# A change to a kernel

A Trainium2 kernel in raw Bass. Each change is traced through the code before it is run; then its result is given, and at the end why.

## The inputs

The reference program's inputs, by name, type and shape:

~~~text
r_price: float32 [2048]
r_x_cat: int32 [26, 2048]
L0_rec_emb_tables: float32 [26, 12500, 64]
L0_rec_Wp: float32 [1, 64]
L0_rec_bp: float32 [64]
L0_rec_W1: float32 [64, 128]
L0_rec_b1: float32 [128]
L0_rec_W2: float32 [128, 64]
L0_rec_b2: float32 [64]
L0_rec_Wt1: float32 [415, 256]
L0_rec_bt1: float32 [256]
L0_rec_Wt2: float32 [256, 1]
L0_rec_bt2: float32 [1]
~~~

## The kernel

This version passes the check below.

~~~python
from contextlib import ExitStack
import concourse.bass as bass
from concourse import mybir
FIELDS, VOCAB, BATCH, D = 26, 12500, 2048, 64
BM1, BM2, TM1 = 128, 64, 256
P = 128
TILES = BATCH // P
SLOTS = FIELDS + 1
PAD = 32
QUAD = 32
GROUP = P // QUAD
HALF = P // 2
UNITS = 4
UNIT = P // UNITS
SIDE = UNIT // 2
COLS = FIELDS // UNITS
SHARED = UNITS * COLS
GROUPS = HALF // GROUP
ROUNDS = 2
RG = GROUPS // ROUNDS
SLABS = -(-SLOTS // GROUP)
BANK = 512
CHUNKS = [(0, 14), (14, 26)]
NC = len(CHUNKS)
LAST = TILES - 1
PAIR = 2 * COLS + 1
UNIT_COLS = [[PAIR * (n // 2) + (COLS + 1) * (n % 2) + g for g in range(COLS + 1 - n % 2)] for n in range(UNITS)]
LATE = 3 * UNIT
EARLY = 2 * P - LATE
FINE_ROUNDS = UNITS
FINE_RG = GROUPS // FINE_ROUNDS
BATCHES = [(0, 4), (4, 8), (8, 12), (12, 14), (14, 16)]
DENSE = BATCH // BANK
WIDE = 4
BUFFERS = 1
SP_FIELD, ACT_FIELD = FIELDS - 1, FIELDS - 2
SP_TILES = (2, 4, 5, 7, 8, 10, 11, 13, 14)
ACT_TILES = (2, 4, 6, 8, 10, 12)
ROW_TILES = SP_TILES + ACT_TILES
PAIRS = sorted(set(ROW_TILES))
REGS = 32
FIRST_ROWS, AFTER_FIRST_CHUNK, AFTER_CHUNKS, AFTER_ROUND = 24, 32, 12, (12, 8)
ROW_BYTES = 4 * D
WARM = (0, 0, 4, 4)
NPAIR = SLOTS * (SLOTS - 1) // 2
ROW = FIELDS * D
WP, BP, B1, B2, BT1, WT2, BT2 = 0, 1, 2, 3, 4, 6, 8
CONSTS = 9
def rec_kernel(nc, price, x_cat, x_rows, table, consts, w1, w2, wt1_pairs, wt1_dense, out):
    fp32, i32, u32, u8 = mybir.dt.float32, mybir.dt.int32, mybir.dt.uint32, mybir.dt.uint8
    ALU, ACT = mybir.AluOpType, mybir.ActivationFunctionType
    with ExitStack() as ctx:
        def sb(name, shape, dt=fp32):
            return ctx.enter_context(nc.sbuf_tensor(name, shape, dt))
        def pb(name, shape):
            return ctx.enter_context(nc.psum_tensor(name, shape, fp32))
        def sem(name):
            return ctx.enter_context(nc.semaphore(name))
        raw_idx = sb("raw_idx", [P, TILES * FIELDS], i32)
        field_base = sb("field_base", [P, FIELDS], i32)
        wrap = sb("wrap", [P, TILES * FIELDS])
        wrapped = sb("wrapped", [P, TILES * FIELDS])
        clamped = sb("clamped", [P, TILES * FIELDS])
        row_idx = sb("row_idx", [P, TILES * FIELDS], u32)
        gathered = sb("gathered", [P, BUFFERS * ROW])
        by_row = len(ROW_TILES) * P
        by_row_raw = sb("by_row_raw", [1, by_row], i32)
        by_row_wrap, by_row_wrapped = sb("by_row_wrap", [1, by_row]), sb("by_row_wrapped", [1, by_row])
        by_row_clamped = sb("by_row_clamped", [1, by_row])
        by_row_at = sb("by_row_at", [1, by_row], i32)
        pairs_of = sb("pairs_of", [P, len(PAIRS) * 2 * D])
        feats = sb("feats", [P, HALF, PAD])
        gram = sb("gram", [P, 2 * SLABS * WIDE * P])
        ident = sb("ident", [P, P])
        price_bc = sb("price_bc", [P, BATCH])
        dense = sb("dense", [D, BANK])
        hidden = sb("hidden", [BM1, BANK])
        dense_out = sb("dense_out", [BM2, BATCH])
        top = [sb(f"top{m}", [P, WIDE * P]) for m in range(2)]
        scores = sb("scores", [1, BATCH])
        consts_sb = sb("consts_sb", [P, CONSTS])
        w1_sb, w2_sb = sb("w1_sb", [D, BM1]), sb("w2_sb", [BM1, BM2])
        wt1p_sb, wt1d_sb = sb("wt1p_sb", [P, SLABS * TM1]), sb("wt1d_sb", [BM2, TM1])
        def const(col, part=slice(0, P)):
            return consts_sb[part, col:col + 1]
        ps_gram = pb("ps_gram", [P, 4 * BANK])
        ps_trans = pb("ps_trans", [P, 2 * BANK])
        ps_mlp = [pb(f"ps_mlp{i}", [P, BANK]) for i in range(2)]
        first_idx_loaded = sem("first_idx_loaded")
        idx_loaded = sem("idx_loaded")
        by_row_loaded = sem("by_row_loaded")
        sp_rows_made = sem("sp_rows_made")
        act_rows_made = sem("act_rows_made")
        sp_fetched = [sem(f"sp_fetched{n}") for n in range(len(SP_TILES))]
        act_fetched = [sem(f"act_fetched{n}") for n in range(len(ACT_TILES))]
        base_made = sem("base_made")
        idx_step = sem("idx_step")
        rows_made = sem("rows_made")
        small_loaded = sem("small_loaded")
        price_loaded = sem("price_loaded")
        pairs_loaded = sem("pairs_loaded")
        ident_zeroed = sem("ident_zeroed")
        ident_made = sem("ident_made")
        feats_zeroed = sem("feats_zeroed")
        chunk_gathered = [sem(f"chunk_gathered{c}") for c in range(NC)]
        unit_gathered = [sem(f"unit_gathered{n}") for n in range(UNITS)]
        chunk_transposed = [sem(f"chunk_transposed{c}") for c in range(NC)]
        unit_transposed = sem("unit_transposed")
        trans_evac_dve = sem("trans_evac_dve")
        trans_evac_act = sem("trans_evac_act")
        dense_made = sem("dense_made")
        dense_slot_set = sem("dense_slot_set")
        hidden_summed = sem("hidden_summed")
        hidden_made = sem("hidden_made")
        dense_out_summed = sem("dense_out_summed")
        dense_out_made = sem("dense_out_made")
        gram_done = sem("gram_done")
        gram_evac_dve = sem("gram_evac_dve")
        gram_evac_act = sem("gram_evac_act")
        top_summed = [sem(f"top_summed{m}") for m in range(2)]
        top_made = [sem(f"top_made{m}") for m in range(2)]
        score_summed = sem("score_summed")
        score_stored = sem("score_stored")
        out_written = sem("out_written")
        rows = table.rearrange("f v d -> (f v) d")
        table_bytes = table.rearrange("f v d -> (f v d)").bitcast(u8).rearrange("(o n) -> o n", o=1)
        gram_to = gram[:, :].rearrange("p (w j n h g s) -> p w n h g j s", w=2, j=SLABS, n=WIDE, h=2, g=GROUPS, s=GROUP)
        gram_from = ps_gram[:, :].rearrange("p (h g s j c) -> p h g s j c", h=2, g=RG, s=GROUP, j=PAD // GROUP, c=GROUP)
        gram_unit = gram[:, :].rearrange("p (w j n u h g s) -> p w n u h g j s", w=2, j=SLABS, n=WIDE, u=UNITS, h=2,
                                         g=FINE_RG, s=GROUP)
        fine_from = ps_gram[:, :].rearrange("p (r h g s j c) -> p r h g s j c", r=2, h=2, g=FINE_RG, s=GROUP,
                                            j=PAD // GROUP, c=GROUP)
        def by_gpsimd(t, f):
            return not (f == SP_FIELD and t in SP_TILES or f == ACT_FIELD and t in ACT_TILES)
        def gathers_before(c, t):
            return sum(by_gpsimd(s, f) for s in range(t) for f in range(*CHUNKS[c]))
        def field_at(t, f, n):
            if t in PAIRS and f >= ACT_FIELD:
                at = (2 * PAIRS.index(t) + f - ACT_FIELD) * D
                return pairs_of[:, at:at + n * D]
            at = ((t % BUFFERS) * FIELDS + f) * D
            return gathered[:, at:at + n * D]
        def fetch_rows(eng, name, t, f, at, p0, n, done):
            row_of = [eng.alloc_register(f"{name}_{t}_{p0 + k}") for k in range(n)]
            eng.load(row_of, by_row_at[:, at + p0:at + p0 + n])
            for k in range(n):
                row = eng.snap(row_of[k], min_val=0, max_val=(FIELDS * VOCAB - 1) * ROW_BYTES, donate=True)
                eng.dma_start(field_at(t, f, 1)[p0 + k:p0 + k + 1, :].bitcast(u8), table_bytes[:, bass.ds(row, ROW_BYTES)])\
                    .then_inc(done, 16)
        batch_of = {t: n for n, (a, b) in enumerate(BATCHES) for t in range(a, b)}
        def width(n):
            return (BATCHES[n][1] - BATCHES[n][0]) * P
        def rounds_before(t):
            return ROUNDS * min(t, LAST - 1) + FINE_ROUNDS * max(t - LAST + 1, 0)
        def evacuate_gram(copy, t, r, quads):
            n = batch_of[t]
            w, k = n % 2, t - BATCHES[n][0]
            for s in quads:
                for c in range(GROUP):
                    to, part = slice(QUAD * c, QUAD * (c + 1)), slice(QUAD * s, QUAD * (s + 1))
                    if t == LAST:
                        last = copy(gram_unit[to, w, k, r, :, :, :, s], fine_from[part, r % 2, :, :, s, 0:SLABS, c])
                    elif t == LAST - 1:
                        last = copy(gram_to[to, w, k, :, FINE_RG * r:FINE_RG * (r + 1), :, s],
                                    fine_from[part, r % 2, :, :, s, 0:SLABS, c])
                    else:
                        last = copy(gram_to[to, w, k, :, RG * r:RG * (r + 1), :, s], gram_from[part, :, :, s, 0:SLABS, c])
            return last
        def evacuate_chunk(copy, c, q):
            f0, f1 = CHUNKS[c]
            n = (f1 - f0) // 2
            src = ps_trans[:, 0:n * P].rearrange("p (k h b) -> p h b k", k=n, h=2)
            for h in range(2):
                last = copy(feats[D * h:D * (h + 1), :, 1 + f0 + q:f1 + q:2], src[D * q:D * (q + 1), h, :, :])
            return last
        def evacuate_unit(copy, n, kk):
            src = ps_trans[D * kk:D * (kk + 1), BANK * (n % 2):BANK * (n % 2) + COLS // 2 * P]
            src = src.rearrange("p (m q h b) -> p h m q b", m=COLS // 2, q=UNITS, h=2)
            for h in range(2):
                dst = feats[D * h:D * (h + 1), SIDE * n:SIDE * (n + 1), 1:1 + SHARED]
                dst = dst.rearrange("p b (m k q) -> p k m q b", m=COLS // 2, k=2, q=UNITS)
                last = copy(dst[:, kk], src[:, h])
            return last
        def evacuate_shared(copy, n):
            at = BANK * (n % 2) + COLS // 2 * P
            src = ps_trans[0:D, at:at + P].rearrange("p (w e h b) -> p h w e b", w=2, e=2, h=2)
            for h in range(2):
                dst = feats[D * h:D * (h + 1), SIDE * n:SIDE * (n + 2), SLOTS - 2:SLOTS]
                last = copy(dst.rearrange("p (w b) e -> p w e b", w=2), src[:, h])
            return last
        last_batch = batch_of[LAST]
        def last_part(m, late):
            if not late:
                return slice(0, EARLY), ps_mlp[m][:, 0:EARLY]
            return slice(EARLY, 2 * P), ps_trans[:, BANK * m:BANK * m + LATE]
        block = ctx.enter_context(nc.Block())
        @block.sync
        def _(sp):
            sp.dma_start(raw_idx[:, 0:FIELDS], x_cat[:, 0:FIELDS]).then_inc(first_idx_loaded, 16)
            sp.dma_start(raw_idx[:, FIELDS:], x_cat[:, FIELDS:]).then_inc(idx_loaded, 16)
            sp.dma_start(by_row_raw[:, :], x_rows).then_inc(by_row_loaded, 16)
            sp.dma_start(price_bc[:, :], price.rearrange("(o b) -> o b", o=1).to_broadcast([P, BATCH])).then_inc(price_loaded, 16)
            sp.dma_start(wt1p_sb[:, :], wt1_pairs).then_inc(pairs_loaded, 16)
            for n, t in enumerate(SP_TILES):
                sp.wait_ge(sp_rows_made, 1 if n == 0 else 2)
                for p0 in range(0, P, REGS):
                    fetch_rows(sp, "sp_row", t, SP_FIELD, n * P, p0, REGS, sp_fetched[n])
            for late in range(2):
                part = slice(BATCH - LATE, BATCH) if late else slice(0, BATCH - LATE)
                sp.wait_ge(score_stored, len(BATCHES) + late)
                sp.dma_start(out.rearrange("(o b) -> o b", o=1)[:, part], scores[:, part]).then_inc(out_written, 16)
            sp.wait_ge(out_written, 16 * 2)
        @block.gpsimd
        def _(pool):
            pool.iota(field_base[:, :], pattern=[[VOCAB, FIELDS]], base=0, channel_multiplier=0).then_inc(base_made, 1)
            pool.memset(ident[:, :], 0.0).then_inc(ident_zeroed, 1)
            pool.wait_ge(ident_zeroed, 1)
            pool.affine_select(out=ident[:, :], in_=ident[:, :], compare_op=ALU.not_equal, fill=1.0,
                               base=0, pattern=[[-1, P]], channel_multiplier=1).then_inc(ident_made, 1)
            def gather(t, f, done):
                at = t * FIELDS + f
                pool.indirect_dma_start(out=field_at(t, f, 1), out_offset=None, in_=rows,
                                        in_offset=bass.IndirectOffsetOnAxis(ap=row_idx[:, at:at + 1], axis=0))\
                    .then_inc(done, 16)
            for t in range(LAST):
                if t == 0:
                    pool.wait_ge(rows_made, 1)
                else:
                    pool.wait_ge(rows_made, 2)
                for c, (f0, f1) in enumerate(CHUNKS):
                    if t > 0:
                        pool.wait_ge(chunk_gathered[c], 16 * gathers_before(c, t))
                    if t > 0:
                        pool.wait_ge(chunk_transposed[c], t)
                    for f in range(f0, f1):
                        if by_gpsimd(t, f):
                            gather(t, f, chunk_gathered[c])
            pool.wait_ge(rows_made, 2 + 3 * UNITS)
            pool.wait_ge(chunk_transposed[0], LAST)
            for n in range(UNITS):
                if n == 2:
                    pool.wait_ge(chunk_transposed[1], LAST)
                for col in UNIT_COLS[n]:
                    gather(LAST, col, unit_gathered[n])
        @block.scalar
        def _(act):
            act.dma_start(consts_sb[:, :], consts).then_inc(small_loaded, 16)
            act.dma_start(w1_sb[:, :], w1).then_inc(small_loaded, 16)
            act.dma_start(w2_sb[:, :], w2).then_inc(small_loaded, 16)
            act.dma_start(wt1d_sb[:, :], wt1_dense).then_inc(small_loaded, 16)
            act.wait_ge(small_loaded, 16 * 4)
            act.wait_ge(price_loaded, 16)
            act.wait_ge(feats_zeroed, 1)
            def dense_features(dst, part, first, n):
                return nc.scalar.activation(dst, price_bc[part, first:first + n], ACT.Identity,
                                            bias=const(BP, part), scale=const(WP, part))
            issued = [0]
            def fetch_some(n):
                if issued[0] == 0:
                    act.wait_ge(act_rows_made, 1)
                while n > 0 and issued[0] < len(ACT_TILES) * P:
                    k, p0 = divmod(issued[0], P)
                    now = min(n, P - p0, REGS)
                    fetch_rows(act, "act_row", ACT_TILES[k], ACT_FIELD, (len(SP_TILES) + k) * P, p0, now, act_fetched[k])
                    issued[0] += now
                    n -= now
            def odd_fields(c, t):
                act.wait_ge(chunk_transposed[c], t + 1)
                evacuate_chunk(nc.scalar.copy, c, 1).then_inc(trans_evac_act, 1)
            def odd_unit(n):
                act.wait_ge(unit_transposed, n + 1)
                evacuate_unit(nc.scalar.copy, n, 1).then_inc(trans_evac_act, 1)
            def gram_round(r, t):
                act.wait_ge(gram_done, rounds_before(t) + r + 1)
                evacuate_gram(nc.scalar.copy, t, r, (2, 3)).then_inc(gram_evac_act, 1)
            def dense_slots(t):
                if t < LAST:
                    dense_features(feats[0:D, :, 0], slice(0, D), t * P, HALF).then_inc(dense_slot_set, 1)
                    dense_features(feats[D:P, :, 0], slice(D, P), t * P + HALF, HALF).then_inc(dense_slot_set, 1)
                    return
                for h in range(2):
                    part = slice(D * h, D * (h + 1))
                    prices = price_bc[part, t * P:(t + 1) * P].rearrange("p (n h k) -> p h n k", n=UNITS, h=2)[:, h]
                    nc.scalar.activation(feats[part, :, 0].rearrange("p (n k) -> p n k", n=UNITS), prices, ACT.Identity,
                                         bias=const(BP, part), scale=const(WP, part)).then_inc(dense_slot_set, 1)
            def dense_batch(k):
                dense_features(dense[:, :], slice(0, D), k * BANK, BANK).then_inc(dense_made, 1)
            def hidden_relu(k):
                act.wait_ge(hidden_summed, k + 1)
                nc.scalar.activation(hidden[:, :], ps_mlp[0][:, :], ACT.Relu, bias=const(B1)).then_inc(hidden_made, 1)
            def dense_out_relu(k):
                act.wait_ge(dense_out_summed, k + 1)
                nc.scalar.activation(dense_out[:, k * BANK:(k + 1) * BANK], ps_mlp[1][0:BM2, :], ACT.Relu,
                                     bias=const(B2, slice(0, BM2))).then_inc(dense_out_made, 1)
            def top_relu(n):
                act.wait_ge(top_summed[0], n + 1)
                nc.scalar.activation(top[0][:, 0:width(n)], ps_mlp[0][:, 0:width(n)], ACT.Relu, bias=const(BT1))\
                    .then_inc(top_made[0], 1)
            def part_relu(late):
                part, sums = last_part(0, late)
                act.wait_ge(top_summed[0], last_batch + 1 + late)
                nc.scalar.activation(top[0][:, part], sums, ACT.Relu, bias=const(BT1)).then_inc(top_made[0], 1)
            def store_scores(n):
                act.wait_ge(score_summed, n + 1)
                nc.scalar.activation(scores[:, BATCHES[n][0] * P:BATCHES[n][1] * P], ps_mlp[0][0:1, 0:width(n)],
                                     ACT.Identity, bias=const(BT2, slice(0, 1))).then_inc(score_stored, 1)
            def store_part(late):
                part, _ = last_part(0, late)
                first = BATCHES[last_batch][0] * P
                act.wait_ge(score_summed, last_batch + 1 + late)
                nc.scalar.activation(scores[:, first + part.start:first + part.stop],
                                     ps_mlp[late][0:1, 0:part.stop - part.start],
                                     ACT.Identity, bias=const(BT2, slice(0, 1))).then_inc(score_stored, 1)
            fetch_some(FIRST_ROWS)
            for t in range(LAST):
                n = batch_of[t]
                first = t == BATCHES[n][0] and n > 0
                odd_fields(0, t)
                dense_slots(t)
                if t < DENSE:
                    dense_batch(t)
                if first:
                    top_relu(n - 1)
                fetch_some(AFTER_FIRST_CHUNK)
                odd_fields(1, t)
                if t < DENSE:
                    hidden_relu(t)
                if first:
                    store_scores(n - 1)
                fetch_some(AFTER_CHUNKS)
                for r in range(ROUNDS if t < LAST - 1 else FINE_ROUNDS):
                    gram_round(r, t)
                    if r < ROUNDS:
                        fetch_some(AFTER_ROUND[r])
                if t < DENSE:
                    dense_out_relu(t)
            t = LAST
            dense_slots(t)
            odd_unit(0)
            gram_round(0, t)
            odd_unit(1)
            part_relu(0)
            gram_round(1, t)
            odd_unit(2)
            gram_round(2, t)
            store_part(0)
            odd_unit(3)
            gram_round(3, t)
            part_relu(1)
            store_part(1)
        @block.vector
        def _(dve):
            steps = [0]
            def step(instruction):
                instruction.then_inc(idx_step, 1)
                steps[0] += 1
                dve.wait_ge(idx_step, steps[0])
            def clamp(a, b):
                step(nc.vector.tensor_scalar(wrap[:, a:b], raw_idx[:, a:b], 0.0, float(VOCAB), ALU.is_lt, ALU.mult))
                step(nc.vector.tensor_tensor(wrapped[:, a:b], wrap[:, a:b], raw_idx[:, a:b], ALU.add))
                step(nc.vector.tensor_scalar(clamped[:, a:b], wrapped[:, a:b], 0.0, float(VOCAB - 1), ALU.max, ALU.min))
            dve.wait_ge(first_idx_loaded, 16)
            clamp(0, FIELDS)
            dve.wait_ge(base_made, 1)
            nc.vector.tensor_tensor(row_idx[:, 0:FIELDS], clamped[:, 0:FIELDS], field_base[:, :], ALU.add)\
                .then_inc(rows_made, 1)
            def row_addresses(a, b, field, made):
                step(nc.vector.tensor_scalar(by_row_wrap[:, a:b], by_row_raw[:, a:b], 0.0, float(VOCAB), ALU.is_lt, ALU.mult))
                step(nc.vector.tensor_tensor(by_row_wrapped[:, a:b], by_row_wrap[:, a:b], by_row_raw[:, a:b], ALU.add))
                step(nc.vector.tensor_scalar(by_row_clamped[:, a:b], by_row_wrapped[:, a:b], 0.0, float(VOCAB - 1),
                                             ALU.max, ALU.min))
                nc.vector.tensor_scalar(by_row_at[:, a:b], by_row_clamped[:, a:b], float(field * VOCAB), float(ROW_BYTES),
                                        ALU.add, ALU.mult).then_inc(made, 1)
            dve.wait_ge(by_row_loaded, 16)
            row_addresses(0, P, SP_FIELD, sp_rows_made)
            dve.wait_ge(idx_loaded, 16)
            clamp(FIELDS, TILES * FIELDS)
            a, b, e = FIELDS, (TILES - 1) * FIELDS, TILES * FIELDS
            nc.vector.tensor_tensor(row_idx[:, a:b].rearrange("p (t f) -> p t f", f=FIELDS),
                                    clamped[:, a:b].rearrange("p (t f) -> p t f", f=FIELDS),
                                    field_base[:, :].rearrange("p (o f) -> p o f", o=1)
                                    .to_broadcast([P, TILES - 2, FIELDS]), ALU.add).then_inc(rows_made, 1)
            for q in range(UNITS):
                part = slice(UNIT * q, UNIT * (q + 1))
                to = row_idx[part, b:e].rearrange("p (k c) -> p k c", c=PAIR)
                from_ = clamped[part, b:e].rearrange("p (k c) -> p k c", c=PAIR)
                base = field_base[part, 0:SHARED].rearrange("p (o g q) -> p q o g", o=1, q=UNITS)[:, q]
                for c in (0, COLS + 1):
                    nc.vector.tensor_tensor(to[:, :, c:c + COLS], from_[:, :, c:c + COLS],
                                            base.to_broadcast([UNIT, 2, COLS]), ALU.add).then_inc(rows_made, 1)
                nc.vector.tensor_tensor(to[:, :, COLS], from_[:, :, COLS],
                                        field_base[part, SHARED + q % 2:SHARED + q % 2 + 1].to_broadcast([UNIT, 2]),
                                        ALU.add).then_inc(rows_made, 1)
            row_addresses(len(SP_TILES) * P, by_row, ACT_FIELD, act_rows_made)
            row_addresses(P, len(SP_TILES) * P, SP_FIELD, sp_rows_made)
            nc.vector.memset(feats[:, :, :], 0.0).then_inc(feats_zeroed, 1)
            dve.wait_ge(feats_zeroed, 1)
            dve.wait_ge(small_loaded, 16 * 4)
            def even_fields(c, t):
                dve.wait_ge(chunk_transposed[c], t + 1)
                evacuate_chunk(nc.vector.tensor_copy, c, 0).then_inc(trans_evac_dve, 1)
            def even_unit(n):
                dve.wait_ge(unit_transposed, n + 1)
                if n % 2 == 0:
                    evacuate_shared(nc.vector.tensor_copy, n)
                evacuate_unit(nc.vector.tensor_copy, n, 0).then_inc(trans_evac_dve, 1)
            def gram_round(r, t):
                dve.wait_ge(gram_done, rounds_before(t) + r + 1)
                evacuate_gram(nc.vector.tensor_copy, t, r, (0, 1)).then_inc(gram_evac_dve, 1)
            def top_relu(n):
                dve.wait_ge(top_summed[1], n + 1)
                nc.vector.tensor_scalar(top[1][:, 0:width(n)], ps_mlp[1][:, 0:width(n)], const(BT1 + 1), 0.0,
                                        ALU.add, ALU.max).then_inc(top_made[1], 1)
            def part_relu(late):
                part, sums = last_part(1, late)
                dve.wait_ge(top_summed[1], last_batch + 1 + late)
                nc.vector.tensor_scalar(top[1][:, part], sums, const(BT1 + 1), 0.0, ALU.add, ALU.max)\
                    .then_inc(top_made[1], 1)
            for t in range(LAST):
                n = batch_of[t]
                even_fields(0, t)
                if t == BATCHES[n][0] and n > 0:
                    top_relu(n - 1)
                even_fields(1, t)
                for r in range(ROUNDS if t < LAST - 1 else FINE_ROUNDS):
                    gram_round(r, t)
            t = LAST
            for n in range(UNITS):
                even_unit(n)
                gram_round(n, t)
                if n == 1:
                    part_relu(0)
            part_relu(1)
        @block.tensor
        def _(pe):
            pe.wait_ge(ident_made, 1)
            pe.wait_ge(small_loaded, 16 * 4)
            pe.wait_ge(pairs_loaded, 16)
            def keep_warm(place, bank):
                if place > 0:
                    for _ in range(WARM[place - 1]):
                        nc.tensor.matmul(ps_trans[:, BANK * bank:BANK * bank + TM1], ident[:, :], wt1p_sb[:, 0:TM1],
                                         start=True, stop=True)
            def wait_trans_evac(n):
                if n > 0:
                    pe.wait_ge(trans_evac_dve, n)
                    pe.wait_ge(trans_evac_act, n)
            def wait_gram_evac(n):
                if n > 0:
                    pe.wait_ge(gram_evac_dve, n)
                    pe.wait_ge(gram_evac_act, n)
            def transpose_fields(t, f0, f1, to):
                for k in range((f1 - f0) // 2):
                    f = f0 + 2 * k
                    last = nc.tensor.transpose(ps_trans[:, to + k * P:to + (k + 1) * P], field_at(t, f, 2), ident[:, :])
                return last
            def transpose_chunk(t, c):
                f0, f1 = CHUNKS[c]
                wait_trans_evac(NC * t + c)
                pe.wait_ge(chunk_gathered[c], 16 * gathers_before(c, t + 1))
                if t in SP_TILES and f1 > SP_FIELD:
                    pe.wait_ge(sp_fetched[SP_TILES.index(t)], 16 * P)
                if t in ACT_TILES and f1 > ACT_FIELD:
                    pe.wait_ge(act_fetched[ACT_TILES.index(t)], 16 * P)
                transpose_fields(t, f0, f1, 0).then_inc(chunk_transposed[c], 1)
            def transpose_unit(n):
                wait_trans_evac(NC * LAST + max(n - 1, 0))
                keep_warm(n, n % 2)
                pe.wait_ge(unit_gathered[n], 16 * len(UNIT_COLS[n]))
                base = (LAST % BUFFERS) * ROW
                for m in range(COLS // 2):
                    at, to = base + UNIT_COLS[n][2 * m] * D, BANK * (n % 2) + m * P
                    last = nc.tensor.transpose(ps_trans[:, to:to + P], gathered[:, at:at + 2 * D], ident[:, :])
                if n % 2 == 0:
                    at, to = base + UNIT_COLS[n][COLS] * D, BANK * (n % 2) + COLS // 2 * P
                    last = nc.tensor.transpose(ps_trans[0:D, to:to + P], gathered[:, at:at + D], ident[:, :])
                last.then_inc(unit_transposed, 1)
            def hidden_layer(k):
                pe.wait_ge(dense_made, k + 1)
                if k > 0:
                    pe.wait_ge(hidden_made, k)
                nc.tensor.matmul(ps_mlp[0][:, :], w1_sb[:, :], dense[:, :], start=True, stop=True).then_inc(hidden_summed, 1)
            def dense_out_layer(k):
                pe.wait_ge(hidden_made, k + 1)
                if k > 0:
                    pe.wait_ge(dense_out_made, k)
                nc.tensor.matmul(ps_mlp[1][0:BM2, :], w2_sb[:, :], hidden[:, :], start=True, stop=True)\
                    .then_inc(dense_out_summed, 1)
            def gram_matmuls(first, groups, to, apart):
                for g in range(groups):
                    for h in range(2):
                        at = (first + g) * GROUP
                        group = feats[D * h:D * (h + 1), at:at + GROUP, :].rearrange("p s j -> p (s j)")
                        out_at = to + h * apart + g * P
                        last = nc.tensor.matmul(ps_gram[:, out_at:out_at + P], group, group, start=True, stop=True)
                return last
            def gram_round(t, r):
                wait_trans_evac(NC * (t + 1))
                pe.wait_ge(dense_slot_set, 2 * (t + 1))
                wait_gram_evac(ROUNDS * t + r)
                gram_matmuls(RG * r, RG, 0, 2 * BANK).then_inc(gram_done, 1)
            def fine_round(t, r):
                if t == LAST:
                    wait_trans_evac(NC * LAST + r + 1)
                else:
                    wait_trans_evac(NC * (t + 1))
                pe.wait_ge(dense_slot_set, 2 * (t + 1))
                wait_gram_evac(rounds_before(t) + (max(r - 1, 0) if t < LAST else r - 1))
                for g in range(FINE_RG):
                    for h in range(2):
                        at = (FINE_RG * r + g) * GROUP
                        group = feats[D * h:D * (h + 1), at:at + GROUP, :].rearrange("p s j -> p (s j)")
                        to = 2 * BANK * (r % 2) + h * BANK + g * P
                        last = nc.tensor.matmul(ps_gram[:, to:to + P], group, group, start=True, stop=True)
                last.then_inc(gram_done, 1)
            def top_sums(n, m, part, to, rounds):
                a, first = BATCHES[n][0] * P, (n % 2) * SLABS * WIDE * P
                nc.tensor.matmul(to, wt1d_sb[:, m * P:(m + 1) * P], dense_out[:, a + part.start:a + part.stop],
                                 start=True, stop=False)
                wait_gram_evac(rounds)
                for j in range(SLABS):
                    at = first + j * WIDE * P
                    last = nc.tensor.matmul(to, wt1p_sb[:, j * TM1 + m * P:j * TM1 + (m + 1) * P],
                                            gram[:, at + part.start:at + part.stop], start=False, stop=(j == SLABS - 1))
                last.then_inc(top_summed[m], 1)
            def top_layer(n):
                pe.wait_ge(dense_out_made, DENSE)
                if n > 0:
                    pe.wait_ge(score_stored, n)
                for m in range(2):
                    top_sums(n, m, slice(0, width(n)), ps_mlp[m][:, 0:width(n)], rounds_before(BATCHES[n][1]))
            def top_part(m, late):
                if not late:
                    pe.wait_ge(score_stored, last_batch)
                top_sums(last_batch, m, *last_part(m, late), rounds_before(LAST) + (FINE_ROUNDS if late else 1))
            def score(n):
                for m in range(2):
                    pe.wait_ge(top_made[m], n + 1)
                    last = nc.tensor.matmul(ps_mlp[0][0:1, 0:width(n)], const(WT2 + m), top[m][:, 0:width(n)],
                                            start=(m == 0), stop=(m == 1))
                last.then_inc(score_summed, 1)
            def score_part(late):
                part, _ = last_part(0, late)
                for m in range(2):
                    pe.wait_ge(top_made[m], last_batch + 1 + late)
                    last = nc.tensor.matmul(ps_mlp[late][0:1, 0:part.stop - part.start], const(WT2 + m), top[m][:, part],
                                            start=(m == 0), stop=(m == 1))
                last.then_inc(score_summed, 1)
            for t in range(LAST):
                n = batch_of[t]
                first = t == BATCHES[n][0] and n > 0
                transpose_chunk(t, 0)
                if first:
                    top_layer(n - 1)
                transpose_chunk(t, 1)
                if t < DENSE:
                    hidden_layer(t)
                if first:
                    score(n - 1)
                if t < LAST - 1:
                    gram_round(t, 0)
                    gram_round(t, 1)
                else:
                    for r in range(FINE_ROUNDS):
                        fine_round(t, r)
                if t < DENSE:
                    dense_out_layer(t)
            for n in range(UNITS):
                transpose_unit(n)
                if n == 1:
                    top_part(0, 0)
                fine_round(LAST, n)
                if n == 1:
                    top_part(1, 0)
                if n == 2:
                    score_part(0)
            keep_warm(UNITS, 0)
            for m in range(2):
                top_part(m, 1)
            score_part(1)
def pair_places():
    slot = [f + 1 for f in range(FIELDS)] + [0]
    places = []
    for a in range(SLOTS):
        for b in range(a + 1, SLOTS):
            i, j = sorted((slot[a], slot[b]))
            places.append((QUAD * (j % GROUP) + i, j // GROUP))
    return places
def kernel(**inputs):
    import numpy as _np
    import concourse.bacc as _bacc
    from concourse import mybir as _mybir
    from concourse.bass_utils import run_bass_kernel_spmd as _run
    x = {k: _np.asarray(v) for k, v in inputs.items()}
    wt1 = x["L0_rec_Wt1"]
    at = _np.array(pair_places())
    pairs = _np.zeros((P, SLABS, TM1), wt1.dtype)
    pairs[at[:, 0], at[:, 1]] = wt1[:NPAIR]
    consts = _np.zeros((P, CONSTS), wt1.dtype)
    for half in (0, D):
        consts[half:half + D, WP] = x["L0_rec_Wp"][0]
        consts[half:half + D, BP] = x["L0_rec_bp"]
    consts[:BM1, B1] = x["L0_rec_b1"]
    consts[:BM2, B2] = x["L0_rec_b2"]
    consts[:, BT1:BT1 + 2] = x["L0_rec_bt1"].reshape(2, P).T
    consts[:, WT2:WT2 + 2] = x["L0_rec_Wt2"].reshape(2, P).T
    consts[0, BT2] = x["L0_rec_bt2"][0]
    cat = x["r_x_cat"].reshape(FIELDS, TILES, P)
    idx = cat.transpose(2, 1, 0).copy()
    last = cat[:, -1].reshape(FIELDS, UNITS, 2, SIDE)
    own = last[:SHARED].reshape(COLS, UNITS, UNITS, 2, SIDE).transpose(1, 3, 4, 2, 0).reshape(P, UNITS, COLS)
    shared = last[SHARED:].reshape(2, 2, 2, 2, SIDE).transpose(2, 0, 3, 4, 1).reshape(P, 2)
    for n in range(UNITS):
        idx[:, -1, UNIT_COLS[n][0]:UNIT_COLS[n][0] + COLS] = own[:, n]
        if n % 2 == 0:
            idx[:, -1, UNIT_COLS[n][COLS]] = shared[:, n // 2]
    idx = idx.reshape(P, TILES * FIELDS)
    laid = {
        "price": x["r_price"],
        "x_cat": idx,
        "x_rows": _np.concatenate([x["r_x_cat"][f, t * P:(t + 1) * P] for f, tiles in
                                   ((SP_FIELD, SP_TILES), (ACT_FIELD, ACT_TILES)) for t in tiles]).reshape(1, -1),
        "table": x["L0_rec_emb_tables"],
        "consts": consts,
        "w1": x["L0_rec_W1"], "w2": x["L0_rec_W2"],
        "wt1_pairs": pairs.reshape(P, SLABS * TM1), "wt1_dense": wt1[NPAIR:],
    }
    nc = _bacc.Bacc("TRN2", target_bir_lowering=False, num_devices=1)
    arrays, args = {}, []
    for name, a in laid.items():
        a = _np.ascontiguousarray(a)
        arrays[f"in_{name}"] = a
        args.append(nc.dram_tensor(f"in_{name}", a.shape, _mybir.dt.from_np(a.dtype), kind="ExternalInput").ap())
    out = nc.dram_tensor("out_0", (BATCH,), _mybir.dt.float32, kind="ExternalOutput").ap()
    rec_kernel(nc, *args, out)
    r = _run(nc, [arrays], core_ids=[0])
    return r.results[0]["out_0"]
~~~

## The check

Each version is built for the chip and then run in the instruction-level simulator with its race detector on. The run must end, and the outputs must be finite and agree with the reference within bounds. A version can fail by a data race, a semaphore race, a deadlock, NaN or inf, wrong values, a read of memory that it has not written, or a refusal by the build. The simulator fills memory that was never written with NaN and refuses most reads of bytes that still belong to an earlier tile.

## Change 1, to the kernel above

~~~diff
--- before.py
+++ after.py
@@ -37,16 +37,21 @@
 SP_TILES = (2, 4, 5, 7, 8, 10, 11, 13, 14)
 ACT_TILES = (2, 4, 6, 8, 10, 12)
 ROW_TILES = SP_TILES + ACT_TILES
+SP_COLUMNS = [(t, SP_FIELD) for t in SP_TILES]
+ACT_COLUMNS = [(t, ACT_FIELD) for t in ACT_TILES]
+AT_ONCE = 4
+BY_ROW = SP_COLUMNS[:AT_ONCE] + ACT_COLUMNS[:AT_ONCE] + SP_COLUMNS[AT_ONCE:] + ACT_COLUMNS[AT_ONCE:]
+ADDRESS_GROUPS = -(-len(BY_ROW) // AT_ONCE)
 PAIRS = sorted(set(ROW_TILES))
 REGS = 32
-FIRST_ROWS, AFTER_FIRST_CHUNK, AFTER_CHUNKS, AFTER_ROUND = 24, 32, 12, (12, 8)
+FIRST_ROWS, AFTER_FIRST_CHUNK, AFTER_CHUNKS, AFTER_ROUND = 40, 32, 12, (12, 8)
 ROW_BYTES = 4 * D
 WARM = (0, 0, 4, 4)
 NPAIR = SLOTS * (SLOTS - 1) // 2
 ROW = FIELDS * D
 WP, BP, B1, B2, BT1, WT2, BT2 = 0, 1, 2, 3, 4, 6, 8
 CONSTS = 9
-def rec_kernel(nc, price, x_cat, x_rows, table, consts, w1, w2, wt1_pairs, wt1_dense, out):
+def rec_kernel(nc, price, x_cat, table, consts, w1, w2, wt1_pairs, wt1_dense, out):
     fp32, i32, u32, u8 = mybir.dt.float32, mybir.dt.int32, mybir.dt.uint32, mybir.dt.uint8
     ALU, ACT = mybir.AluOpType, mybir.ActivationFunctionType
     with ExitStack() as ctx:
@@ -58,16 +63,13 @@
             return ctx.enter_context(nc.semaphore(name))
         raw_idx = sb("raw_idx", [P, TILES * FIELDS], i32)
         field_base = sb("field_base", [P, FIELDS], i32)
+        last_base = sb("last_base", [P, 2 * (PAIR + 1)], i32)
         wrap = sb("wrap", [P, TILES * FIELDS])
         wrapped = sb("wrapped", [P, TILES * FIELDS])
-        clamped = sb("clamped", [P, TILES * FIELDS])
         row_idx = sb("row_idx", [P, TILES * FIELDS], u32)
         gathered = sb("gathered", [P, BUFFERS * ROW])
-        by_row = len(ROW_TILES) * P
-        by_row_raw = sb("by_row_raw", [1, by_row], i32)
-        by_row_wrap, by_row_wrapped = sb("by_row_wrap", [1, by_row]), sb("by_row_wrapped", [1, by_row])
-        by_row_clamped = sb("by_row_clamped", [1, by_row])
-        by_row_at = sb("by_row_at", [1, by_row], i32)
+        by_row_idx = sb("by_row_idx", [P, TILES * 2])
+        by_row_at = sb("by_row_at", [1, len(BY_ROW) * P], i32)
         pairs_of = sb("pairs_of", [P, len(PAIRS) * 2 * D])
         feats = sb("feats", [P, HALF, PAD])
         gram = sb("gram", [P, 2 * SLABS * WIDE * P])
@@ -88,12 +90,13 @@
         ps_mlp = [pb(f"ps_mlp{i}", [P, BANK]) for i in range(2)]
         first_idx_loaded = sem("first_idx_loaded")
         idx_loaded = sem("idx_loaded")
-        by_row_loaded = sem("by_row_loaded")
-        sp_rows_made = sem("sp_rows_made")
-        act_rows_made = sem("act_rows_made")
+        by_row_picked = sem("by_row_picked")
+        addresses_summed = sem("addresses_summed")
+        addresses_made = sem("addresses_made")
         sp_fetched = [sem(f"sp_fetched{n}") for n in range(len(SP_TILES))]
         act_fetched = [sem(f"act_fetched{n}") for n in range(len(ACT_TILES))]
         base_made = sem("base_made")
+        last_base_made = sem("last_base_made")
         idx_step = sem("idx_step")
         rows_made = sem("rows_made")
         small_loaded = sem("small_loaded")
@@ -140,7 +143,10 @@
                 return pairs_of[:, at:at + n * D]
             at = ((t % BUFFERS) * FIELDS + f) * D
             return gathered[:, at:at + n * D]
-        def fetch_rows(eng, name, t, f, at, p0, n, done):
+        def address_group(t, f):
+            return BY_ROW.index((t, f)) // AT_ONCE
+        def fetch_rows(eng, name, t, f, p0, n, done):
+            at = BY_ROW.index((t, f)) * P
             row_of = [eng.alloc_register(f"{name}_{t}_{p0 + k}") for k in range(n)]
             eng.load(row_of, by_row_at[:, at + p0:at + p0 + n])
             for k in range(n):
@@ -178,7 +184,7 @@
             src = src.rearrange("p (m q h b) -> p h m q b", m=COLS // 2, q=UNITS, h=2)
             for h in range(2):
                 dst = feats[D * h:D * (h + 1), SIDE * n:SIDE * (n + 1), 1:1 + SHARED]
-                dst = dst.rearrange("p b (m k q) -> p k m q b", m=COLS // 2, k=2, q=UNITS)
+                dst = dst.rearrange("p b (q m k) -> p k m q b", m=COLS // 2, k=2, q=UNITS)
                 last = copy(dst[:, kk], src[:, h])
             return last
         def evacuate_shared(copy, n):
@@ -198,13 +204,12 @@
         def _(sp):
             sp.dma_start(raw_idx[:, 0:FIELDS], x_cat[:, 0:FIELDS]).then_inc(first_idx_loaded, 16)
             sp.dma_start(raw_idx[:, FIELDS:], x_cat[:, FIELDS:]).then_inc(idx_loaded, 16)
-            sp.dma_start(by_row_raw[:, :], x_rows).then_inc(by_row_loaded, 16)
             sp.dma_start(price_bc[:, :], price.rearrange("(o b) -> o b", o=1).to_broadcast([P, BATCH])).then_inc(price_loaded, 16)
             sp.dma_start(wt1p_sb[:, :], wt1_pairs).then_inc(pairs_loaded, 16)
             for n, t in enumerate(SP_TILES):
-                sp.wait_ge(sp_rows_made, 1 if n == 0 else 2)
+                sp.wait_ge(addresses_made, address_group(t, SP_FIELD) + 1)
                 for p0 in range(0, P, REGS):
-                    fetch_rows(sp, "sp_row", t, SP_FIELD, n * P, p0, REGS, sp_fetched[n])
+                    fetch_rows(sp, "sp_row", t, SP_FIELD, p0, REGS, sp_fetched[n])
             for late in range(2):
                 part = slice(BATCH - LATE, BATCH) if late else slice(0, BATCH - LATE)
                 sp.wait_ge(score_stored, len(BATCHES) + late)
@@ -235,7 +240,7 @@
                     for f in range(f0, f1):
                         if by_gpsimd(t, f):
                             gather(t, f, chunk_gathered[c])
-            pool.wait_ge(rows_made, 2 + 3 * UNITS)
+            pool.wait_ge(rows_made, 3)
             pool.wait_ge(chunk_transposed[0], LAST)
             for n in range(UNITS):
                 if n == 2:
@@ -248,20 +253,20 @@
             act.dma_start(w1_sb[:, :], w1).then_inc(small_loaded, 16)
             act.dma_start(w2_sb[:, :], w2).then_inc(small_loaded, 16)
             act.dma_start(wt1d_sb[:, :], wt1_dense).then_inc(small_loaded, 16)
-            act.wait_ge(small_loaded, 16 * 4)
-            act.wait_ge(price_loaded, 16)
-            act.wait_ge(feats_zeroed, 1)
+            for g in range(ADDRESS_GROUPS):
+                a, b = g * AT_ONCE * P, min((g + 1) * AT_ONCE, len(BY_ROW)) * P
+                act.wait_ge(addresses_summed, g + 1)
+                nc.scalar.mul(by_row_at[:, a:b], ps_gram[0:1, a:b], float(ROW_BYTES)).then_inc(addresses_made, 1)
             def dense_features(dst, part, first, n):
                 return nc.scalar.activation(dst, price_bc[part, first:first + n], ACT.Identity,
                                             bias=const(BP, part), scale=const(WP, part))
             issued = [0]
             def fetch_some(n):
-                if issued[0] == 0:
-                    act.wait_ge(act_rows_made, 1)
                 while n > 0 and issued[0] < len(ACT_TILES) * P:
                     k, p0 = divmod(issued[0], P)
                     now = min(n, P - p0, REGS)
-                    fetch_rows(act, "act_row", ACT_TILES[k], ACT_FIELD, (len(SP_TILES) + k) * P, p0, now, act_fetched[k])
+                    act.wait_ge(addresses_made, address_group(ACT_TILES[k], ACT_FIELD) + 1)
+                    fetch_rows(act, "act_row", ACT_TILES[k], ACT_FIELD, p0, now, act_fetched[k])
                     issued[0] += now
                     n -= now
             def odd_fields(c, t):
@@ -312,6 +317,9 @@
                                      ps_mlp[late][0:1, 0:part.stop - part.start],
                                      ACT.Identity, bias=const(BT2, slice(0, 1))).then_inc(score_stored, 1)
             fetch_some(FIRST_ROWS)
+            act.wait_ge(small_loaded, 16 * 4)
+            act.wait_ge(price_loaded, 16)
+            act.wait_ge(feats_zeroed, 1)
             for t in range(LAST):
                 n = batch_of[t]
                 first = t == BATCHES[n][0] and n > 0
@@ -355,44 +363,40 @@
                 instruction.then_inc(idx_step, 1)
                 steps[0] += 1
                 dve.wait_ge(idx_step, steps[0])
-            def clamp(a, b):
+            def wrap_around(a, b):
                 step(nc.vector.tensor_scalar(wrap[:, a:b], raw_idx[:, a:b], 0.0, float(VOCAB), ALU.is_lt, ALU.mult))
-                step(nc.vector.tensor_tensor(wrapped[:, a:b], wrap[:, a:b], raw_idx[:, a:b], ALU.add))
-                step(nc.vector.tensor_scalar(clamped[:, a:b], wrapped[:, a:b], 0.0, float(VOCAB - 1), ALU.max, ALU.min))
-            dve.wait_ge(first_idx_loaded, 16)
-            clamp(0, FIELDS)
-            dve.wait_ge(base_made, 1)
-            nc.vector.tensor_tensor(row_idx[:, 0:FIELDS], clamped[:, 0:FIELDS], field_base[:, :], ALU.add)\
-                .then_inc(rows_made, 1)
-            def row_addresses(a, b, field, made):
-                step(nc.vector.tensor_scalar(by_row_wrap[:, a:b], by_row_raw[:, a:b], 0.0, float(VOCAB), ALU.is_lt, ALU.mult))
-                step(nc.vector.tensor_tensor(by_row_wrapped[:, a:b], by_row_wrap[:, a:b], by_row_raw[:, a:b], ALU.add))
-                step(nc.vector.tensor_scalar(by_row_clamped[:, a:b], by_row_wrapped[:, a:b], 0.0, float(VOCAB - 1),
-                                             ALU.max, ALU.min))
-                nc.vector.tensor_scalar(by_row_at[:, a:b], by_row_clamped[:, a:b], float(field * VOCAB), float(ROW_BYTES),
-                                        ALU.add, ALU.mult).then_inc(made, 1)
-            dve.wait_ge(by_row_loaded, 16)
-            row_addresses(0, P, SP_FIELD, sp_rows_made)
-            dve.wait_ge(idx_loaded, 16)
-            clamp(FIELDS, TILES * FIELDS)
-            a, b, e = FIELDS, (TILES - 1) * FIELDS, TILES * FIELDS
-            nc.vector.tensor_tensor(row_idx[:, a:b].rearrange("p (t f) -> p t f", f=FIELDS),
-                                    clamped[:, a:b].rearrange("p (t f) -> p t f", f=FIELDS),
-                                    field_base[:, :].rearrange("p (o f) -> p o f", o=1)
-                                    .to_broadcast([P, TILES - 2, FIELDS]), ALU.add).then_inc(rows_made, 1)
+                step(nc.vector.scalar_tensor_tensor(wrapped[:, a:b], raw_idx[:, a:b], float(VOCAB - 1), wrap[:, a:b],
+                                                    ALU.min, ALU.add))
+            own_base = last_base[:, :].rearrange("p (n g) -> p n g", n=UNITS)[:, :, 0:COLS]
             for q in range(UNITS):
                 part = slice(UNIT * q, UNIT * (q + 1))
-                to = row_idx[part, b:e].rearrange("p (k c) -> p k c", c=PAIR)
-                from_ = clamped[part, b:e].rearrange("p (k c) -> p k c", c=PAIR)
-                base = field_base[part, 0:SHARED].rearrange("p (o g q) -> p q o g", o=1, q=UNITS)[:, q]
-                for c in (0, COLS + 1):
-                    nc.vector.tensor_tensor(to[:, :, c:c + COLS], from_[:, :, c:c + COLS],
-                                            base.to_broadcast([UNIT, 2, COLS]), ALU.add).then_inc(rows_made, 1)
-                nc.vector.tensor_tensor(to[:, :, COLS], from_[:, :, COLS],
-                                        field_base[part, SHARED + q % 2:SHARED + q % 2 + 1].to_broadcast([UNIT, 2]),
-                                        ALU.add).then_inc(rows_made, 1)
-            row_addresses(len(SP_TILES) * P, by_row, ACT_FIELD, act_rows_made)
-            row_addresses(P, len(SP_TILES) * P, SP_FIELD, sp_rows_made)
+                nc.vector.memset(own_base[part], q * COLS * VOCAB).then_inc(last_base_made, 1)
+                nc.vector.memset(last_base[part, :].rearrange("p (k c) -> p k c", k=2)[:, :, COLS],
+                                 (SHARED + q % 2) * VOCAB).then_inc(last_base_made, 1)
+            dve.wait_ge(base_made, 1)
+            dve.wait_ge(last_base_made, 2 * UNITS)
+            nc.vector.tensor_tensor(own_base, own_base, field_base[:, 0:COLS].rearrange("p (o g) -> p o g", o=1)
+                                    .to_broadcast([P, UNITS, COLS]), ALU.add).then_inc(last_base_made, 1)
+            dve.wait_ge(first_idx_loaded, 16)
+            wrap_around(0, FIELDS)
+            nc.vector.scalar_tensor_tensor(row_idx[:, 0:FIELDS], wrapped[:, 0:FIELDS], 0.0, field_base[:, :],
+                                           ALU.max, ALU.add).then_inc(rows_made, 1)
+            dve.wait_ge(idx_loaded, 16)
+            wrap_around(FIELDS, TILES * FIELDS)
+            a, b, e = FIELDS, (TILES - 1) * FIELDS, TILES * FIELDS
+            nc.vector.scalar_tensor_tensor(row_idx[:, a:b].rearrange("p (t f) -> p t f", f=FIELDS),
+                                           wrapped[:, a:b].rearrange("p (t f) -> p t f", f=FIELDS), 0.0,
+                                           field_base[:, :].rearrange("p (o f) -> p o f", o=1)
+                                           .to_broadcast([P, TILES - 2, FIELDS]), ALU.max, ALU.add).then_inc(rows_made, 1)
+            dve.wait_ge(last_base_made, 2 * UNITS + 1)
+            nc.vector.scalar_tensor_tensor(row_idx[:, b:e].rearrange("p (k c) -> p k c", k=2),
+                                           wrapped[:, b:e].rearrange("p (k c) -> p k c", k=2), 0.0,
+                                           last_base[:, :].rearrange("p (k c) -> p k c", k=2)[:, :, 0:PAIR],
+                                           ALU.max, ALU.add).then_inc(rows_made, 1)
+            dve.wait_ge(rows_made, 3)
+            nc.vector.tensor_copy(by_row_idx[:, :].rearrange("p (t f) -> p t f", f=2),
+                                  row_idx[:, :].rearrange("p (t f) -> p t f", f=FIELDS)[:, :, ACT_FIELD:])\
+                .then_inc(by_row_picked, 1)
             nc.vector.memset(feats[:, :, :], 0.0).then_inc(feats_zeroed, 1)
             dve.wait_ge(feats_zeroed, 1)
             dve.wait_ge(small_loaded, 16 * 4)
@@ -434,6 +438,14 @@
         @block.tensor
         def _(pe):
             pe.wait_ge(ident_made, 1)
+            pe.wait_ge(by_row_picked, 1)
+            for k, (t, f) in enumerate(BY_ROW):
+                col = 2 * t + f - ACT_FIELD
+                summed = nc.tensor.matmul(ps_gram[0:1, k * P:(k + 1) * P], by_row_idx[:, col:col + 1], ident[:, :],
+                                          start=True, stop=True)
+                if (k + 1) % AT_ONCE == 0 or k == len(BY_ROW) - 1:
+                    summed.then_inc(addresses_summed, 1)
+            pe.wait_ge(addresses_made, ADDRESS_GROUPS)
             pe.wait_ge(small_loaded, 16 * 4)
             pe.wait_ge(pairs_loaded, 16)
             def keep_warm(place, bank):
@@ -608,7 +620,7 @@
     cat = x["r_x_cat"].reshape(FIELDS, TILES, P)
     idx = cat.transpose(2, 1, 0).copy()
     last = cat[:, -1].reshape(FIELDS, UNITS, 2, SIDE)
-    own = last[:SHARED].reshape(COLS, UNITS, UNITS, 2, SIDE).transpose(1, 3, 4, 2, 0).reshape(P, UNITS, COLS)
+    own = last[:SHARED].reshape(UNITS, COLS, UNITS, 2, SIDE).transpose(0, 3, 4, 2, 1).reshape(P, UNITS, COLS)
     shared = last[SHARED:].reshape(2, 2, 2, 2, SIDE).transpose(2, 0, 3, 4, 1).reshape(P, 2)
     for n in range(UNITS):
         idx[:, -1, UNIT_COLS[n][0]:UNIT_COLS[n][0] + COLS] = own[:, n]
@@ -618,8 +630,6 @@
     laid = {
         "price": x["r_price"],
         "x_cat": idx,
-        "x_rows": _np.concatenate([x["r_x_cat"][f, t * P:(t + 1) * P] for f, tiles in
-                                   ((SP_FIELD, SP_TILES), (ACT_FIELD, ACT_TILES)) for t in tiles]).reshape(1, -1),
         "table": x["L0_rec_emb_tables"],
         "consts": consts,
         "w1": x["L0_rec_W1"], "w2": x["L0_rec_W2"],
~~~

### Trace

1. Hunks in order.
- Constants: `SP_COLUMNS`, `ACT_COLUMNS`, `AT_ONCE = 4`, `BY_ROW`, `ADDRESS_GROUPS` are added. `FIRST_ROWS` goes from 24 to 40.
- Signature: `x_rows` is dropped.
- Buffers: `last_base` [128, 28] i32, `by_row_idx` [128, 32] and `by_row_at` [1, 1920] are in. `clamped` and the other by_row buffers are out.
- Semaphores: `by_row_picked`, `addresses_summed`, `addresses_made`, `last_base_made` replace three.
- `fetch_rows` finds its offset from `BY_ROW`.
- `evacuate_unit`: the destination order becomes `(q m k)`.
- SP: one load goes, and it waits on `addresses_made`.
- Pool: the last wait on `rows_made` becomes 3.
- ACT: four `nc.scalar.mul` from `ps_gram`; three waits move below `fetch_some(FIRST_ROWS)`.
- DVE: the index arithmetic is rewritten.
- PE: 15 small matmuls into `ps_gram`.
- Host: the `own` order changes, `x_rows` goes.

2. Group table. `BY_ROW` is 4 + 4 + 5 + 2 = 15 entries, so `ADDRESS_GROUPS` = 4. Group 0: SP tiles 2, 4, 5, 7. Group 1: ACT tiles 2, 4, 6, 8. Group 2: SP tiles 8, 10, 11, 13. Group 3: SP tile 14, ACT tiles 10, 12. Each 128-column entry k lands at 128k, so group g fills columns 512g to 512g+511, exactly one bank; group 3 ends at 1920. No matmul crosses a bank.

3. Do PE and ACT collide in a bank? PE increments `addresses_summed` at k = 3, 7, 11, 14, on the group's last matmul; matmuls finish in program order. ACT waits `g + 1`, then reads bank g while PE writes bank g+1 or later. The Trainium skill's PSUM page makes collision a matter of bank and quadrant, and these banks differ. Later gram matmuls return to bank 0 only after `pe.wait_ge(addresses_made, ADDRESS_GROUPS)`. Each small matmul has `start=True, stop=True` and nothing accumulates, so clearing the bank's bits loses no sum.

4. Operands of those matmuls: stationary `by_row_idx[:, col:col + 1]`, K = 128 and M = 1; moving `ident`, N = 128; output partition 0. `ident_made` and `by_row_picked` are waited first. Output element j is the index of partition j. All terms but one are zero times a finite number: `by_row_idx` is written in all 32 columns by the tensor_copy. The largest value, 324999, fits fp32 exactly.
The ACT multiply by 256 gives up to 83,199,744, a 19-bit integer times 2^8, so exact before conversion to i32. It equals `max_val`. ACT may read PSUM and write SBUF.

5. Does col select the right field? `2 * t + f - ACT_FIELD` against a copy of fields 24 and 25 of each tile: f = 24 gives 2t, f = 25 gives 2t+1. Tile 15 has a different layout, but no `BY_ROW` entry names it. The rows already contain the base f·12500, and the multiply is by 4·64 = 256 bytes. Correct addresses.

6. Index arithmetic. `wrap` is 12500 for negative raw, else 0. `wrapped` = min(raw, 12499) + wrap; then max 0, plus base. raw = -1 gives 12499; raw = 12500 gives 12499; raw = -20000 gives -7500, then 0. The old clamp gave the same. Each `step` is waited, so `wrap` and `wrapped` are complete before use. Both SBUF inputs start at partition 0, so the two-quadrant hang condition is not met. Patterns are at most partition plus two free dimensions.

7. `last_base`. Viewed n = 4, g = 7, `own_base` takes g 0 to 5: columns 0–5, 7–12, 14–19, 21–26. The shared memset in view k = 2, c = 14 takes columns 6 and 20. The reader takes `[:, :, 0:PAIR]`, c 0 to 12: columns 0–12 and 14–26, all written. Columns 13 and 27 are never written; are they read? The slice stops at 13 within each 14, so no.
The eight memsets give 8; the wait `2 * UNITS` precedes the in-place add, which brings 9, and `2 * UNITS + 1` is waited before the read. `base_made` covers `field_base`. Unit q partitions get q·6·12500 + g·12500: field 6q + g.

8. Host against that. `last[:24]` reshaped (q, g, n, h, s) and transposed to (q, h, s, n, g): partition 32q + 16h + s holds field 6q + g for sample unit n. `UNIT_COLS` are 0–6, 7–12, 13–19, 20–25, matching k = 2, c = 13 with shared at c = 6. The shared index has partition unit 2·x + e, hence field 24 + q % 2, which the memset adds.
In `evacuate_unit`, the transpose's partition half kk and block m hold g = 2m + kk, column q·32 + h·16 + b. The destination slot is 1 + 6q + 2m + kk under `(q m k)`. Source and destination shapes are both [64, 3, 4, 16]. It agrees.

9. Row writes: columns 0–25, 26–389, 390–415 give three increments of `rows_made`. Pool waits 1, 2 and 3; tile 0 reads only the first range, tiles 1 to 14 the second, the last tile the third. DVE runs in order and is the only incrementer. `dve.wait_ge(rows_made, 3)` precedes the copy that reads `row_idx`.

10. Register loads. SP waits `address_group + 1`: 1 for tiles 2, 4, 5, 7, then 3, then 4 for tile 14. ACT waits 2 or 4 in `fetch_some`, even for its own writes, before `eng.load`. ACT alone increments `addresses_made`, in order. The later groups it writes are disjoint columns from those SP is loading.

11. The 40 first rows are split 32 and 8, within `REGS`, with distinct names. Rows issued before tile t are 40 + 64t; ACT tile t needs 64(t + 2)/2·… corrected: tile 2 needs 128, tile 4 needs 256, tile 12 needs 768, that is 64t. Enough issues precede ACT's wait on chunk 1, so PE's wait on `act_fetched` can be met.

12. Start-up cycle? DVE reaches `by_row_picked` needing only index DMAs and `base_made`. PE then sums, ACT multiplies, PE continues. ACT issues its constant DMAs before waiting, and SP issues its five loads before its first address wait. The moved waits on `small_loaded`, `price_loaded` and `feats_zeroed` still precede the first ACT read of constants, price or write of `feats`. No cycle appears.

13. Remaining names: the host dictionary order matches the new signature, and no printed line still uses `clamped`, `by_row_raw` or `sp_rows_made`. SBUF use shrinks. Argument order of `scalar_tensor_tensor` is (out, in, scalar, in, op, op), used consistently; its builder is not printed.

14. Weighing: no fault was found. The riskiest new access is the borrowing of `ps_gram`, closed by `pe.wait_ge(addresses_made, ADDRESS_GROUPS)` and by one bank per group. The forecast is a pass, with some doubt left for builder rules on the new instructions.

Verdict before the run: it passes the check (chance of passing: 87 in 100).

### Result

The version was refused by the build.

~~~text
AssertionError: integer add on dt.int32: both inputs are broadcast or strided along the free dim; the exact integer add streams one of them contiguously — copy one to a contiguous tile first
  line 645, in kernel: rec_kernel(nc, *args, out)
  line 359, in rec_kernel: @block.vector
  line 378, in _: nc.vector.tensor_tensor(own_base, own_base, field_base[:, 0:COLS].rearrange("p (o g) -> p o g", o=1)
~~~

## Trying a fix

The message refuses a `tensor_tensor` add on `dt.int32` whose inputs are both broadcast or strided along the free dimension. In the named line, `own_base` takes 6 of every 7 columns of `last_base`, and the other input repeats `field_base[:, 0:COLS]` over 4 units. The change declares `last_base` as `i32`, like `field_base` and the output, so the exact integer add is chosen and finds no contiguous input. The replaced code added fp32 `clamped` views to equally broadcast `field_base` views, and that version built. A repair can supply a contiguous input or leave the integer path. An fp32 `last_base` does the latter without another buffer: its largest value is 25 * 12500 = 312500, exact below 2^24, and its only reader adds it to fp32 `wrapped`. The other adds already have an fp32 input.

~~~diff
--- before.py
+++ after.py
@@ -64,5 +64,5 @@
         raw_idx = sb("raw_idx", [P, TILES * FIELDS], i32)
         field_base = sb("field_base", [P, FIELDS], i32)
-        last_base = sb("last_base", [P, 2 * (PAIR + 1)], i32)
+        last_base = sb("last_base", [P, 2 * (PAIR + 1)])
         wrap = sb("wrap", [P, TILES * FIELDS])
         wrapped = sb("wrapped", [P, TILES * FIELDS])
@@ -371,7 +371,7 @@
             for q in range(UNITS):
                 part = slice(UNIT * q, UNIT * (q + 1))
-                nc.vector.memset(own_base[part], q * COLS * VOCAB).then_inc(last_base_made, 1)
+                nc.vector.memset(own_base[part], float(q * COLS * VOCAB)).then_inc(last_base_made, 1)
                 nc.vector.memset(last_base[part, :].rearrange("p (k c) -> p k c", k=2)[:, :, COLS],
-                                 (SHARED + q % 2) * VOCAB).then_inc(last_base_made, 1)
+                                 float((SHARED + q % 2) * VOCAB)).then_inc(last_base_made, 1)
             dve.wait_ge(base_made, 1)
             dve.wait_ge(last_base_made, 2 * UNITS)
~~~

The add now has one fp32 and one int32 input, as the earlier working adds had, so the integer rule should not apply. Both dtypes take 4 bytes, so space, ranges and semaphore counts stay as they were. The memsets receive floats to match the tile. The remaining risk is a second fault hidden behind the refusal, in `scalar_tensor_tensor` with mixed dtypes or in the address matmuls; a pass is likelier. Chance of passing: 84 in 100.

The patched version passed the check.

The run confirms that an fp32 `last_base` gets past the refusal, that no second fault stood behind it, and that the outputs agree; the patched version was not run on a chip. The patch cures the fault for the check and gives up no order and no part of the change. The `float(...)` wraps were not tested alone. "Its only reader" is false: the in-place add reads `last_base` too, through `own_base`.

## Why change 1 failed

The rule comes from the message: when the integer add is exact, one of its inputs has to stream contiguously along the free dimension. Before the change these adds took fp32 `clamped` as an input, which kept them off the integer path although their views were strided and broadcast too. The patched line returns to that form. The values stay exact, since the Trainium skill's VectorE page puts the limit of its fp32 arithmetic at 2^24.

On a chip. The build refuses this version, so no program exists and nothing reaches a chip.

The trace in hindsight. Step 7 missed the fault. It checked the columns, counts and bases of `last_base` but did not ask whether an add with three i32 operands is legal in these views. For legality, step 6 looked only at partitions and dimension counts, and step 13 put its doubt on `scalar_tensor_tensor`, which the patched version builds and runs.

The printed code showed the oddity: the passing kernel's `tensor_tensor` adds take fp32 `clamped`, `wrap` or `by_row_wrap` beside an i32 operand and none is all i32, while this one is. The contiguity demand itself came with the message. The Trainium skill's GPSIMD page describes an exact add for operands all of one 32-bit integer dtype on that engine, a hint that such an add can be a form of its own.

Step 12 miscounts: with the `by_row_raw` load gone, SP issues four loads before its first address wait, not five. The patched version keeps that start-up order and passed.

To carry over. When a change adds an `nc.vector.tensor_tensor` add whose inputs and output are all i32, check the free-dimension pattern of both inputs: this builder refuses that exact integer add when each of them is strided or broadcast.
